# Bias evacuation moved from the Vector engine to the Scalar engine, and next-tile LayerNorm statistics and rsqrt reordered in the batch-boundary slot

A Trainium2 kernel in raw Bass, reviewed for correctness before it was run.

## The reference

~~~python
import numpy as np
import jax
import jax.numpy as jnp
def _softmax(x, axis=-1):
    return jax.nn.softmax(x, axis=axis)
def _gelu(x):
    return jax.nn.gelu(x, approximate=True)
def _silu(x):
    return jax.nn.silu(x)
def _sigmoid(x):
    return jax.nn.sigmoid(x)
def _layernorm(x, axis=-1, eps=1e-05):
    m = jnp.mean(x, axis=axis, keepdims=True)
    v = jnp.var(x, axis=axis, keepdims=True)
    return (x - m) / jnp.sqrt(v + eps)
def _scatter_add(tgt, idx, src, axis=0):
    return tgt.at[idx].add(src)
def _segment_sum(src, seg, n):
    return jax.ops.segment_sum(src, seg, n)
kernel_name = 'mk_xattn_ffn_d1_seqx_r2_da9967'
def setup_inputs(seed: int=0):
    np.random.seed(seed)
    _w = jnp.asarray
    def _rec_inputs():
        import jax
        import jax.numpy as jnp
        _rk = jax.random.key(seed)
        x = 0.0002279 + 0.9999 * jax.random.normal(jax.random.fold_in(_rk, 1), (16, 1024, 512), jnp.float32)
        _lenS = 1024 - jax.random.randint(jax.random.fold_in(_rk, 7), (16,), 0, max(1, 1024 // 4) + 1, jnp.int32)
        _lenS2 = 64 - jax.random.randint(jax.random.fold_in(_rk, 8), (16,), 0, max(1, 64 // 4) + 1, jnp.int32)
        _ctx_1024P = jax.random.normal(jax.random.fold_in(_rk, 11), (16, 16, 512), jnp.float32)
        _ctx_1024c = jax.random.dirichlet(jax.random.fold_in(_rk, 511), 0.3 * jnp.ones((16,), jnp.float32), (16, 64))
        _ctx_1024t = jnp.einsum('bsk,bkd->bsd', _ctx_1024c, _ctx_1024P)
        _ctx_1024t = _ctx_1024t * jax.lax.rsqrt(jnp.mean(jnp.square(_ctx_1024t)) + 1e-12) * 0.953939
        ctx_1024 = -0.000392918 + 0.999932 * (_ctx_1024t + 0.3 * jax.random.normal(jax.random.fold_in(_rk, 611), (16, 64, 512), jnp.float32))
        fside_Bx16_0 = 0.119436 + 0.907674 * jax.random.normal(jax.random.fold_in(_rk, 12), (16, 16), jnp.float32)
        return (x, ctx_1024, fside_Bx16_0)
    x, ctx_1024, fside_Bx16_0 = _rec_inputs()
    def _L0_xattn_setup():
        import jax, jax.numpy as jnp
        import numpy as np
        DIM = 512
        HEADS = 16
        DIM_HEAD = 64
        INNER = HEADS * DIM_HEAD
        EPS = 1e-05
        def layernorm(x, w, b):
            mu = jnp.mean(x, axis=-1, keepdims=True)
            var = jnp.mean(jnp.square(x - mu), axis=-1, keepdims=True)
            return (x - mu) * jax.lax.rsqrt(var + EPS) * w + b
        key = jax.random.key(seed)
        ks = jax.random.split(key, 9)
        b, n1, n2 = (4, 2048, 128)
        x = jax.random.normal(ks[0], (b, n1, DIM), dtype=jnp.float32)
        latents = jax.random.normal(ks[1], (b, n2, DIM), dtype=jnp.float32)
        shift = jax.random.normal(ks[2], (b, HEADS), dtype=jnp.float32)
        scale = jax.random.normal(ks[3], (b, HEADS), dtype=jnp.float32)
        s = 1.0 / np.sqrt(DIM)
        Wq = jax.random.normal(ks[4], (DIM, INNER), dtype=jnp.float32) * s
        Wkv = jax.random.normal(ks[5], (DIM, 2 * INNER), dtype=jnp.float32) * s
        Wout = jax.random.normal(ks[6], (INNER, DIM), dtype=jnp.float32) * (1.0 / np.sqrt(INNER))
        ln1_w = jnp.ones((DIM,), jnp.float32)
        ln1_b = jnp.zeros((DIM,), jnp.float32)
        ln2_w = jnp.ones((DIM,), jnp.float32)
        ln2_b = jnp.zeros((DIM,), jnp.float32)
        return {'x': x, 'latents': latents, 'shift': shift, 'scale': scale, 'ln1_w': ln1_w, 'ln1_b': ln1_b, 'ln2_w': ln2_w, 'ln2_b': ln2_b, 'Wq': Wq, 'Wkv': Wkv, 'Wout': Wout}
    _L0_xattn_all = _L0_xattn_setup()
    _L0_xattn_in = {k: v for k, v in _L0_xattn_all.items() if k in ('ln1_w', 'ln1_b', 'ln2_w', 'ln2_b', 'Wq', 'Wkv', 'Wout')}
    del _L0_xattn_all
    def _L0_ffn_setup():
        import jax, jax.numpy as jnp
        import numpy as np
        D_MODEL = 512
        key = jax.random.key(seed)
        k_x, k_w, k_a1, k_a2 = jax.random.split(key, 4)
        x = jax.random.normal(k_x, (4, 1024, D_MODEL), dtype=jnp.float32)
        weight = jax.random.normal(k_w, (D_MODEL, D_MODEL), dtype=jnp.float32) * 0.02
        aux_weight1 = jax.random.normal(k_a1, (D_MODEL, D_MODEL), dtype=jnp.float32) * 0.02
        aux_weight2 = jax.random.normal(k_a2, (D_MODEL, D_MODEL), dtype=jnp.float32) * 0.02
        bias = jnp.zeros((D_MODEL,), dtype=jnp.float32)
        return {'x': x, 'weight': weight, 'aux_weight1': aux_weight1, 'aux_weight2': aux_weight2, 'bias': bias}
    _L0_ffn_all = _L0_ffn_setup()
    _L0_ffn_in = {k: v for k, v in _L0_ffn_all.items() if k in ('weight', 'aux_weight1', 'aux_weight2', 'bias')}
    del _L0_ffn_all
    return {'x': x, 'ctx_1024': ctx_1024, 'fside_Bx16_0': fside_Bx16_0, 'L0_xattn_ln1_w': _L0_xattn_in['ln1_w'], 'L0_xattn_ln1_b': _L0_xattn_in['ln1_b'], 'L0_xattn_ln2_w': _L0_xattn_in['ln2_w'], 'L0_xattn_ln2_b': _L0_xattn_in['ln2_b'], 'L0_xattn_Wq': _L0_xattn_in['Wq'], 'L0_xattn_Wkv': _L0_xattn_in['Wkv'], 'L0_xattn_Wout': _L0_xattn_in['Wout'], 'L0_ffn_weight': _L0_ffn_in['weight'], 'L0_ffn_aux_weight1': _L0_ffn_in['aux_weight1'], 'L0_ffn_aux_weight2': _L0_ffn_in['aux_weight2'], 'L0_ffn_bias': _L0_ffn_in['bias']}
def reference(x, ctx_1024, fside_Bx16_0, L0_xattn_ln1_w, L0_xattn_ln1_b, L0_xattn_ln2_w, L0_xattn_ln2_b, L0_xattn_Wq, L0_xattn_Wkv, L0_xattn_Wout, L0_ffn_weight, L0_ffn_aux_weight1, L0_ffn_aux_weight2, L0_ffn_bias):
    import jax
    import jax.numpy as jnp
    def _L0_xattn_ref(x, latents, shift, scale, ln1_w, ln1_b, ln2_w, ln2_b, Wq, Wkv, Wout):
        import jax, jax.numpy as jnp
        import numpy as np
        DIM = 512
        HEADS = 16
        DIM_HEAD = 64
        INNER = HEADS * DIM_HEAD
        EPS = 1e-05
        def layernorm(x, w, b):
            mu = jnp.mean(x, axis=-1, keepdims=True)
            var = jnp.mean(jnp.square(x - mu), axis=-1, keepdims=True)
            return (x - mu) * jax.lax.rsqrt(var + EPS) * w + b
        b = x.shape[0]
        xn = layernorm(x, ln1_w, ln1_b)
        ln = layernorm(latents, ln2_w, ln2_b)
        q = ln @ Wq
        kv = xn @ Wkv
        k, v = jnp.split(kv, 2, axis=-1)
        q = q.reshape(b, -1, HEADS, DIM_HEAD)
        k = k.reshape(b, -1, HEADS, DIM_HEAD)
        v = v.reshape(b, -1, HEADS, DIM_HEAD)
        q = q * (1.0 + scale[:, None, :, None]) + shift[:, None, :, None]
        attn_scale = DIM_HEAD ** (-0.5)
        qk = jnp.einsum('bihd,bjhd->bhij', q.astype(jnp.float32), k.astype(jnp.float32)) * attn_scale
        attn = jax.nn.softmax(qk, axis=-1).astype(v.dtype)
        out = jnp.einsum('bhij,bjhd->bihd', attn, v)
        out = out.reshape(b, -1, INNER)
        return out @ Wout
    def _L0_ffn_ref(x, weight, aux_weight1, aux_weight2, bias):
        import jax, jax.numpy as jnp
        import numpy as np
        D_MODEL = 512
        h = jnp.einsum('btc,cd->btd', x, weight)
        h = jnp.einsum('btc,cd->btd', h, aux_weight1)
        h = jnp.einsum('btc,cd->btd', h, aux_weight2)
        return jnp.tanh(h + bias)
    x = x + _L0_xattn_ref(ctx_1024, _layernorm(x, axis=-1), fside_Bx16_0, fside_Bx16_0, L0_xattn_ln1_w, L0_xattn_ln1_b, L0_xattn_ln2_w, L0_xattn_ln2_b, L0_xattn_Wq, L0_xattn_Wkv, L0_xattn_Wout)
    x = x + _L0_ffn_ref(_layernorm(x, axis=-1), L0_ffn_weight, L0_ffn_aux_weight1, L0_ffn_aux_weight2, L0_ffn_bias)
    return x
_drawn_inputs = setup_inputs
def setup_inputs(seed=0):
    import zlib
    import numpy as np
    out = dict(_drawn_inputs(seed))
    spreads = {'L0_xattn_ln1_w': (1.0, 0.2),
     'L0_xattn_ln1_b': (0.0, 0.1),
     'L0_xattn_ln2_w': (1.0, 0.2),
     'L0_xattn_ln2_b': (0.0, 0.1),
     'L0_ffn_bias': (0.0, 0.1)}
    factors = {}
    for name, (base, spread) in spreads.items():
        noise = np.random.default_rng([zlib.crc32(name.encode()), seed]).standard_normal(out[name].shape)
        drawn = base * np.exp(spread * noise) if base else spread * noise
        out[name] = jnp.asarray(drawn.astype(out[name].dtype))
    for name, factor in factors.items():
        out[name] = (out[name] * factor).astype(out[name].dtype)
    return out
~~~

## The kernel before

This version passed the check below.

Parts that the change does not touch are left out, as marked.

~~~python
from contextlib import ExitStack
import numpy as np
import concourse.bass as bass
from concourse import mybir
F32 = mybir.dt.float32
F32R = mybir.dt.float32r
ALU = mybir.AluOpType
ACT = mybir.ActivationFunctionType
AX_X = mybir.AxisListType.X
P = 128
BANK = 512
EPS = 1e-5
B, ROWS, D = 16, 1024, 512
CTX, H, DH = 64, 16, 64
INNER = H * DH
PAIRS = H // 2
DC = D // P
TPB = ROWS // P
T = B * TPB
RING = 4
SCALE = DH ** -0.5
assert DH == CTX == P // 2 and D == BANK and INNER == 2 * BANK and TPB == 8 and TPB % RING == 0
def build(nc, x, x_turned, ctx_rows, fs_cols, ln1_w, ln1_b, ln2_w, ln2_b, wqT, wkv, wout, ffn_wT, aux1T, aux2,
          ffn_bias, ident_in, out):
    kv_scratch = nc.dram_tensor("kv_scratch", (2, PAIRS, P, B, CTX), F32, kind="Internal").ap()
# ... lines 26 to 28 left out
    with ExitStack() as ctx:
        def sb(name, cols, dt=F32):
            return ctx.enter_context(nc.sbuf_tensor(name, [P, cols], dt))
        def sem(name):
            return ctx.enter_context(nc.semaphore(name))
# ... lines 34 to 38 left out
        bd = sb("bd", PAIRS * 2 * P, F32R)
        ku_hi, ku_lo = sb("ku_hi", PAIRS * CTX, F32R), sb("ku_lo", PAIRS * CTX, F32R)
        xT_hi, xT_lo = sb("xT_hi", D, F32R), sb("xT_lo", D, F32R)
        x2T_hi, x2T_lo = sb("x2T_hi", D, F32R), sb("x2T_lo", D, F32R)
        with nc.sbuf_tensor("stage_more", [P, 4 * D], F32) as stage_more:
# ... lines 44 to 74 left out
        take = carve()
        xr = [take(D) for _ in range(RING)]
        S = [take(INNER) for _ in range(2)]
        xT = [take(D) for _ in range(2)]
        hid = take(D)
        bias = take(INNER)
        kvf, kus = take(PAIRS * CTX), take(PAIRS * CTX)
        m_rest_v, m_cross, m_rest_g = ([y[:, i * 2 * P:(i + 1) * 2 * P] for i in range(2)]
                                       for y in (kus, S[0][:, 0:BANK], S[0][:, BANK:INNER]))
        banks = [ctx.enter_context(nc.psum_tensor(f"bank{i}", [P, BANK], F32)) for i in range(8)]
# ... lines 85 to 88 left out
        def at_least(eng, s, n):
            if not isinstance(n, int) or n > 0:
                eng.wait_ge(s, n)
        def passes(eng, ps, pairs, wait_lo=None, last=True):
            n = 0
            for sh, _, mh, ml in pairs:
# ... lines 95 to 102 left out
        RING_W = 5
# ... lines 104 to 107 left out
        WQ, WO = pairs_of(wqT), pairs_of(wout)
# ... lines 109 to 113 left out
        WV_FIRST = len(chunks)
        chunks += [(wk_v[1, k], M_hi, M_lo, k * 1024, "w3") for k in range(4)]
        WQ_FIRST = len(chunks)
        chunks += [(WQ[g], Wq_hi, Wq_lo, g * 1024, "w3") for g in range(4)]
        chunks += [(WO[g], Wo_hi, Wo_lo, g * 1024, "k") for g in range(4)]
        CHUNKS = len(chunks)
        turn_bank, prod_ps = banks[0:4], banks[4:8]
        CTX_TILES = B * CTX // P
# ... lines 122 to 144 left out
        CENTERED = {c: n for n, c in enumerate((4, 5, *range(WQ_FIRST, WQ_FIRST + 4)))}
# ... lines 146 to 161 left out
        def setup_sp(sp):
# ... lines 163 to 182 left out
            for step, i in steps:
# ... lines 184 to 195 left out
                if step == "kv":
                    which, half, p = kv_where(i)
                    sp.wait_ge(s_kvo, i + 1)
                    sp.dma_start(kv_scratch[which, p, :, half * 8:half * 8 + 8, :],
                                 kv_out[i % 2].rearrange("p (b j) -> p b j", b=8)).then_inc(s_kvst[i % 2], 16)
                if step == "k0":
# ... lines 202 to 215 left out
        def setup_pool(pool):
            pool.memset(minus_half[:], -0.5).then_inc(s_const, 1)
            pool.wait_ge(s_const, 1)
            for step, i in steps:
# ... lines 220 to 241 left out
                if step == "x0":
                    pow1(pool, 0)
        def setup_act(act):
            for step, i in steps:
                if step == "split":
# ... lines 247 to 253 left out
                    if gate == "k":
                        act.wait_ge(s_kv, 24)
                    act.copy(hi[:, col:col + 1024], stage[i % RING_W]).then_inc(s_shi, 1)
                if step in sems_of:
                    made, to_hi, _ = sems_of[step]
                    hi, _, ps = evacuated(step, i)
                    act.wait_ge(made, i + 1)
                    act.copy(hi, ps).then_inc(to_hi, 1)
                if step == "kv":
                    act.wait_ge(s_kv, i + 1)
                    at_least(act, s_kvst[i % 2], 16 * (i // 2))
                    act.copy(kv_out[i % 2], prod_ps[i % 4][:]).then_inc(s_kvo, 1)
                if step == "k0":
                    k_prepare_act(act, 0)
        def setup_dve(dve):
            dve.memset(zero_col[:], 0.0).then_inc(s_ones, 1)
            for half in range(2):
                dve.memset(half_ones[half][:].bitcast(F32), 0.0).then_inc(s_ones, 1)
            dve.memset(bd[:].bitcast(F32), 0.0).then_inc(s_ones, 1)
            dve.wait_ge(s_ones, 4)
            for half in range(2):
                dve.memset(half_ones[half][half * DH:(half + 1) * DH, :].bitcast(F32), 1.0).then_inc(s_ones, 1)
            for step, i in steps:
                if step == "stats":
# ... lines 278 to 336 left out
                if step == "x0":
                    ln1_stats(dve, 0, 0)
        def setup_pe(pe):
            for step, i in pe_steps:
# ... lines 341 to 371 left out
                if step == "kv":
                    which, half, p = kv_where(i)
                    if i == 0:
                        pe.wait_ge(s_slo, WV_FIRST)
                    if i == 8:
                        pe.wait_ge(s_slo, WQ_FIRST)
                    if i in (0, 16):
                        pe.wait_ge(s_turn[2], 4 + 4 * half)
                    if i < 4:
                        pe.wait_ge(s_w3[2], i + 1)
# ... lines 382 to 384 left out
                    st = lambda y, k: y[:, k * INNER + p * P:k * INNER + (p + 1) * P]
                    mo = lambda y, k: y[:, k * 1024 + half * BANK:k * 1024 + (half + 1) * BANK]
                    passes(pe, prod_ps[i % 4][:], [(st(w[0], k), st(w[1], k), mo(N_hi, k), mo(N_lo, k))
                                                   for k in range(DC)]).then_inc(s_kv, 1)
        two = lambda name: [sem(f"{name}{i}") for i in range(2)]
        s_xin = [sem(f"s_xin{i}") for i in range(RING)]
        s_xout = [sem(f"s_xout{i}") for i in range(RING)]
        s_kin, s_vin = sem("s_kin"), sem("s_vin")
        s_bn1, s_ag1, s_var1, s_rs1 = (sem(n) for n in ("s_bn1", "s_ag1", "s_var1", "s_rs1"))
# ... lines 394 to 402 left out
        s_n, s_nh, s_nl = sem("s_n"), sem("s_nh"), sem("s_nl")
        s_bi, s_bs = two("s_bi"), sem("s_bs")
        s_ku, s_ks, s_kuh, s_kh, s_kp = (sem(n) for n in ("s_ku", "s_ks", "s_kuh", "s_kh", "s_kp"))
        s_kul = sem("s_kul")
        s_vh, s_vp = sem("s_vh"), sem("s_vp")
        heads = lambda a: a.rearrange("p (h j) -> p h j", j=CTX)
        half_of = lambda a, q: a[:, q * BANK:(q + 1) * BANK]
        H2 = H // 2
        def diag(part, half):
            blocks = bd[half * DH:(half + 1) * DH, :].rearrange("p (q c) -> p q c", c=2 * P)
            return blocks[:, :, part * P + half * CTX:part * P + (half + 1) * CTX]
        def bd_cols(p, part, n=1):
            return bd[:, (2 * p + part) * P:(2 * p + part + n) * P]
        def dense(y, half):
            return y[half * DH:(half + 1) * DH, :].rearrange("p (q j) -> p q j", j=CTX)
        def of_batch(y, b):
            return y[:, bass.ds(b * PAIRS, PAIRS)].unsqueeze(2).to_broadcast([P, PAIRS, CTX])
        def load_x(sp, u, r):
            at_least(sp, s_xout[r], 4 * (u - r) if not isinstance(u, int) else 16 * (u // RING))
            sp.dma_start(xr[r], x_t[bass.ds(u, 1), :, :].rearrange("o p d -> (o p) d")).then_inc(s_xin[r], 16)
        def load_xT(sp, u, r):
# ... lines 424 to 427 left out
        def load_kv(sp, which, b, s):
            src = kv_scratch[which].rearrange("q p b j -> b p q j")[bass.ds(b, 1)].rearrange("o p q j -> (o p) q j")
            sp.dma_start(kvf.rearrange("p (q j) -> p q j", j=CTX), src).then_inc(s, 16)
        def load_k(sp, b):
            at_least(sp, s_vp, b)
# ... lines 433 to 436 left out
        def k_prepare_pool(pool, b):
            pool.wait_ge(s_kin, 16 * b + 16)
            q = lambda a: a.rearrange("p (q j) -> p q j", j=CTX)
            pool.tensor_tensor(q(kus), q(kvf), of_batch(U_fac, b), ALU.mult).then_inc(s_ku, 1)
            pool.wait_ge(s_ku, b + 1)
# ... lines 442 to 445 left out
        def diag_lo(dve, s_hi, s_done, b):
            dve.wait_ge(s_hi, b + 1)
            for half in range(2):
                last = dve.tensor_tensor(diag(1, half), dense(kvf, half), diag(0, half).bitcast(F32), ALU.subtract)
            last.then_inc(s_done, 1)
        def k_prepare_act(act, b):
            at_least(act, s_bi[1], b)
            act.wait_ge(s_ku, b + 1)
            act.copy(ku_hi[:], kus).then_inc(s_kuh, 1)
            at_least(act, s_n, 8 * b)
            act.wait_ge(s_ks, b + 1)
            for half in range(2):
                last = act.copy(diag(0, half), dense(kvf, half))
            last.then_inc(s_kh, 1)
        def v_prepare_act(act, b):
            act.wait_ge(s_vin, 16 * b + 16)
            act.wait_ge(s_m, 16 * b + 16)
            for half in range(2):
                last = act.copy(diag(0, half), dense(kvf, half))
            last.then_inc(s_vh, 1)
        m_where = lambda c: ((c // 2) % 4, 2 * (c // 8) + c % 2)
        in_pairs = lambda a: a.rearrange("p (i n) -> p i n", i=2)
        def m_ps(c, s):
            return fold_ps[c % 4][:].rearrange("p (i s n) -> p i s n", i=2, s=2)[:, :, s, :]
        def m_part(y, c, dt=F32R):
            dc, g = m_where(c)
            col = dc * INNER + g * 2 * P
            return in_pairs(y[:, col:col + 2 * P].bitcast(dt))
        def m_bank_read(pe, b8, c):
            if c % 2:
                pe.wait_ge(s_mlv, b8 + c // 2 + 1)
            else:
                pe.wait_ge(s_mr, 2 * b8 + c + 1)
                pe.wait_ge(s_mq, b8 + c // 2 + 1)
        def fold_m_pe(pe, b8, cs, free=lambda c: None):
            for c in cs:
                if c == 0:
                    pe.wait_ge(s_kp, b8 // 8 + 1)
                if c < 4:
                    free(c)
                else:
                    m_bank_read(pe, b8, c - 4)
                dc, g = m_where(c)
                for i in range(2):
                    p = 2 * g + i
                    st = lambda y: y[:, p * D + dc * P:p * D + (dc + 1) * P]
                    ps = fold_ps[c % 4][:, i * 2 * P:(i + 1) * 2 * P]
                    pe.matmul(ps, st(Wq_hi), bd_cols(p, 0, 2), start=True, stop=False)
                    mm = pe.matmul(ps[:, 0:P], st(Wq_lo), bd_cols(p, 0), start=False, stop=True)
                mm.then_inc(s_m, 1)
        def bias_pe(pe, b8):
            pe.wait_ge(s_kul, b8 // 8 + 1)
            for half in range(2):
                pe.matmul(bias_ps[half][:], half_ones[half][:], ku_hi[:], start=True, stop=False)
                pe.matmul(bias_ps[half][:], half_ones[half][:], ku_lo[:], start=False, stop=True).then_inc(s_bi[half], 1)
        def m_act(act, b8, cs):
            for c in cs:
                act.wait_ge(s_m, 2 * b8 + c + 1)
                if c % 2 == 0:
                    k = c // 2
                    if k >= 2:
                        act.wait_ge(s_mlg, b8 + k - 1)
                    act.copy(in_pairs(m_cross[k % 2]), m_ps(c, 1)).then_inc(s_mq, 1)
                act.copy(m_part(M_hi, c), m_ps(c, 0)).then_inc(s_mh, 1)
        def m_dve(dve, b8, cs):
            for c in cs:
                k = c // 2
                rest = in_pairs((m_rest_v if c % 2 else m_rest_g)[k % 2])
                if c == 1:
                    dve.wait_ge(s_kul, b8 // 8 + 1)
                if k >= 2:
                    dve.wait_ge(s_mlv if c % 2 else s_mlg, b8 + k - 1)
                dve.wait_ge(s_mh, 2 * b8 + c + 1)
                dve.tensor_tensor(rest, m_ps(c, 0), m_part(M_hi, c, F32), ALU.subtract).then_inc(s_mr, 1)
                if c % 2:
                    dve.wait_ge(s_mr, 2 * b8 + c + 1)
                    dve.tensor_tensor(m_part(M_lo, c), m_ps(c, 1), rest, ALU.add).then_inc(s_mlv, 1)
        def m_pool(pool, b8, ks):
            for k in ks:
                pool.wait_ge(s_mr, 2 * b8 + 2 * k + 1)
                pool.wait_ge(s_mq, b8 + k + 1)
                pool.tensor_tensor(m_part(M_lo, 2 * k), in_pairs(m_rest_g[k % 2]), in_pairs(m_cross[k % 2]),
                                   ALU.add).then_inc(s_mlg, 1)
        def fold_n_pe(pe, b8, ps, free):
            pe.wait_ge(s_vp, b8 // 8 + 1)
            for p in ps:
                if p < 4:
                    free(p)
                else:
                    pe.wait_ge(s_nl, b8 + p - 3)
                mo = lambda y: y[:, p * D:(p + 1) * D]
                passes(pe, fold_ps[p % 4][:], [(bd_cols(p, 0), bd_cols(p, 1), mo(Wo_hi), mo(Wo_lo))]).then_inc(s_n, 1)
        def fold_hi(act, b8, cs, produced, done, dst):
            for c in cs:
                act.wait_ge(produced, b8 + c + 1)
                act.copy(dst(c), fold_ps[c % 4][:]).then_inc(done, 1)
        def fold_lo(dve, b8, cs, produced, done, hi, lo):
            for c in cs:
                dve.wait_ge(produced, b8 + c + 1)
                dve.tensor_tensor(lo(c), fold_ps[c % 4][:], hi(c).bitcast(F32), ALU.subtract).then_inc(done, 1)
        def bias_copy(dve, b8):
            for half in range(2):
                dve.wait_ge(s_bi[half], b8 // 8 + 1)
                last = dve.tensor_copy(bias.rearrange("p (q s j) -> p q s j", s=2, j=CTX)[:, :, half, :],
                                       bias_ps[half][:].rearrange("p (q j) -> p q j", j=CTX))
            last.then_inc(s_bs, 1)
        n_cols = lambda y, c: y[:, c * D:(c + 1) * D]
        N_fold = (s_nh, s_nl, lambda c: n_cols(N_hi, c), lambda c: n_cols(N_lo, c))
        def layernorm_stats(dve, src, bn, mv, var, s_bn_, s_ag_, s_var_, s_rs_, u, mul, add, between=None):
            dve.bn_stats(bn[:], src).then_inc(s_bn_, 1)
            dve.wait_ge(s_bn_, u + 1)
            if between:
                between()
            dve.bn_aggr(mv[:], bn[:]).then_inc(s_ag_, 1)
            dve.wait_ge(s_ag_, u + 1)
            at_least(dve, s_rs_, u)
            dve.tensor_scalar(var[:], mv[:, 1:2], mul, add, ALU.mult, ALU.add).then_inc(s_var_, 1)
        def turn(pe, ps, src, s):
            for k in range(4):
                tr = pe.transpose(ps[:, k * P:(k + 1) * P], src[:, k * P:(k + 1) * P], ident[:])
            tr.then_inc(s, 1)
        def ln1_stats(dve, u, r, between=None):
            x_loaded(dve, u, r)
            layernorm_stats(dve, xr[r], bn1, mv1, var1, s_bn1, s_ag1, s_var1, s_rs1, u, 1.0 + EPS,
                            EPS * EPS, between)
        def pow1(pool, u):
            pool.wait_ge(s_var1, u + 1)
            at_least(pool, s_sb[1], u)
            pool.tensor_tensor(rs1[:], var1[:], minus_half[:], ALU.pow).then_inc(s_rs1, 1)
        def xT_split_hi(act, u, r):
            act.wait_ge(s_xT[r], 8 * (u - r) + 16)
            at_least(act, s_sc[1], u)
            act.copy(xT_hi[:], xT[r]).then_inc(s_xTh, 1)
        def xT_split_lo(dve, u, r):
            dve.wait_ge(s_xTh, u + 1)
            at_least(dve, s_sc[1], u)
            dve.tensor_tensor(xT_lo[:], xT[r], xT_hi[:].bitcast(F32), ALU.subtract).then_inc(s_xTl, 1)
        def parts(t, m):
            known = isinstance(t, int)
            return dict(scores=not known or t < T, following=not known or t + 1 < T,
                        attn=not known or 1 <= t <= T, chain=not known or t >= 2,
                        fold_m=m == 7 and (not known or t + 1 < T), fold_n=m == 0 and (not known or t < T),
                        more=not known or t + TPB < T)
        def ended(t, m):
            back = [2]
            if isinstance(t, int):
                back = [] if t < 2 or t == T else [2] if t < T else [3, 2]
            return [(t - k, (m - k) % RING) for k in back]
        def slot_sp(sp, t, m):
            has = parts(t, m)
            if has["more"] and m == 2:
                load_k(sp, (t + 6) // 8)
            if has["chain"]:
                sp.wait_ge(s_y, t - 1)
                r = (m - 2) % RING
                sp.dma_start(out_t[bass.ds(t - 2, 1), :, :].rearrange("o p d -> (o p) d"), xr[r]).then_inc(s_xout[r], 16)
            if not isinstance(t, int) or t + 2 < T:
                load_xT(sp, t + 2, m % 2)
                load_x(sp, t + 2, (m + 2) % RING)
            if has["more"] and m == 5:
                load_v(sp, (t + 3) // 8)
        def slot_pe(pe, t, m):
            has = parts(t, m)
            first = isinstance(t, int) and t == 0
            attn_first = isinstance(t, int) and t == T
            def turn_x2():
                pe.wait_ge(s_x2, t - 1)
                at_least(pe, s_x2Tl, t - 2)
                turn(pe, x2T_ps, xr[(m - 2) % RING], s_x2T)
            if has["scores"]:
                pe.wait_ge(s_xTh, t + 1)
# ... lines 617 to 630 left out
            def chain():
# ... lines 632 to 635 left out
                def before_lo():
                    if has["fold_m"]:
                        fold_m_pe(pe, t + 1, (0, 1), lambda c: pe.wait_ge(s_sb[c], t + 1))
                    pe.wait_ge(s_x2Tl, t - 1)
                passes(pe, F_ps[:], [(st(x2T_hi, k), st(x2T_lo, k), mo(W3_hi, k), mo(W3_lo, k)) for k in range(DC)],
                       before_lo).then_inc(s_f, 1)
            if has["chain"] and not has["scores"] and not attn_first:
                turn_x2()
            if has["fold_m"]:
                pe.wait_ge(s_x2, t - 1)
                bias_pe(pe, t + 1)
            if has["attn"]:
                if m == 1:
                    pe.wait_ge(s_nl, t + 7)
                for q in range(2):
                    pe.wait_ge(s_p[q], t)
                    at_least(pe, s_pTl[q], t - 1)
                    turn(pe, pT_ps[q], half_of(S[(m - 1) % 2], q), s_pT[q])
            if has["chain"] and not attn_first:
                chain()
            if has["attn"]:
                at_least(pe, s_x2, t - 1)
            if first:
                fold_n_pe(pe, t, range(4), lambda c: pe.wait_ge(s_sb[c], t + 1) if c < 2 else None)
            for quarter in range(4):
                if has["fold_m"]:
                    fold_m_pe(pe, t + 1, ((2, 3, 4), (5, 6, 7), (8, 9, 10, 11), (12, 13, 14, 15))[quarter],
                              lambda c: pe.wait_ge(s_pTl[c - 2], t))
                    if quarter == 0:
                        pe.wait_ge(s_bs, t // 8 + 1)
                if has["attn"]:
                    q, ks = quarter // 2, (2 * quarter, 2 * quarter + 1)
                    pe.wait_ge(s_pTh[q], t)
                    for k in ks:
                        for mv in (N_hi, N_lo):
                            pe.matmul(O_ps[:], pT_hi[:, k * P:(k + 1) * P], n_cols(mv, k),
                                      start=(k == 0 and mv is N_hi), stop=False)
                    pe.wait_ge(s_pTl[q], t)
                    for k in ks:
                        mm = pe.matmul(O_ps[:], pT_lo[:, k * P:(k + 1) * P], n_cols(N_hi, k), start=False, stop=(k == 7))
                    if quarter == 3:
                        mm.then_inc(s_o, 1)
            if has["fold_n"]:
                fold_n_pe(pe, t, range(4 * first, 8), lambda c: pe.wait_ge(s_sb[c], t + 1) if c < 2 else None)
            if has["chain"] and attn_first:
                turn_x2()
                chain()
        def slot_act(act, t, m):
            has = parts(t, m)
            first = isinstance(t, int) and t == 0
            attn_first = isinstance(t, int) and t == T
            def exp(q):
                act.wait_ge(s_sub[q], t + 1)
                s = half_of(S[m % 2], q)
                act.activation(s, s, ACT.Exp).then_inc(s_ex[q], 1)
            def x2T_hi_part():
                act.wait_ge(s_x2T, t - 1)
                at_least(act, s_f, t - 2)
                act.copy(x2T_hi[:], x2T_ps[:]).then_inc(s_x2Th, 1)
            if has["chain"] and not attn_first:
                x2T_hi_part()
            if has["attn"]:
                at_least(act, s_o, t - 1)
                for q in range(2):
                    act.wait_ge(s_pT[q], t)
                    act.copy(half_of(pT_hi, q), pT_ps[q][:]).then_inc(s_pTh[q], 1)
            if has["chain"] and attn_first:
                x2T_hi_part()
            if has["scores"]:
                exp(0)
                if has["following"]:
                    xT_split_hi(act, t + 1, (m + 1) % 2)
                if first:
                    fold_hi(act, t, range(4), s_n, s_nh, N_fold[2])
                exp(1)
            if has["fold_n"] and not first:
                v_prepare_act(act, t // 8)
            if has["more"] and m == 4:
                k_prepare_act(act, (t + 4) // 8)
            if has["fold_m"]:
                m_act(act, t + 1, range(10))
            for u, _ in ended(t, m):
                act.wait_ge(s_fb, u + 1)
                act.activation(hid, hid, ACT.Tanh).then_inc(s_th, 1)
            if has["fold_m"]:
                m_act(act, t + 1, range(10, 16))
            if has["fold_n"]:
                fold_hi(act, t, range(4 * first, 8), s_n, s_nh, N_fold[2])
        def slot_dve(dve, t, m):
            has = parts(t, m)
            first = isinstance(t, int) and t == 0
            r2 = (m - 2) % RING
            attn_first = isinstance(t, int) and t == T
            def x2T_lo_part():
                dve.wait_ge(s_x2Th, t - 1)
                at_least(dve, s_f, t - 2)
                dve.tensor_tensor(x2T_lo[:], x2T_ps[:], x2T_hi[:].bitcast(F32), ALU.subtract).then_inc(s_x2Tl, 1)
            def next_tile():
                ln1_stats(dve, t + 1, (m + 1) % RING, lambda: xT_split_lo(dve, t + 1, (m + 1) % 2))
            def pT_lo_part():
                at_least(dve, s_o, t - 1)
                for q in range(2):
                    dve.wait_ge(s_pTh[q], t)
                    dve.tensor_tensor(half_of(pT_lo, q), pT_ps[q][:], half_of(pT_hi, q).bitcast(F32),
                                      ALU.subtract).then_inc(s_pTl[q], 1)
            def add_bias(u):
                dve.wait_ge(s_f, u + 1)
                at_least(dve, s_y, u)
                dve.wait_ge(s_rs2, u + 1)
                dve.scalar_tensor_tensor(out=hid, in0=F_ps[:], scalar=rs2[:, 0:1], in1=ffn_bias_row[:],
                                         op0=ALU.mult, op1=ALU.add).then_inc(s_fb, 1)
            def read_scores(q):
                dve.wait_ge(s_sc[q], t + 1)
                at_least(dve, s_pT[q], t - 1)
                if m == 0 and q == 0:
                    dve.wait_ge(s_bs, t // 8 + 1)
                    dve.wait_ge(s_mlg, t + 8)
                dve.wait_ge(s_rs1, t + 1)
                dve.scalar_tensor_tensor(out=half_of(S[m % 2], q), in0=S_ps[q][:], scalar=rs1[:, 0:1],
                                         in1=half_of(bias, q), op0=ALU.mult, op1=ALU.add).then_inc(s_sb[q], 1)
            def maximum(q):
                dve.wait_ge(s_sb[q], t + 1)
                dve.tensor_reduce(row_max[m % 2][:, q * H2:(q + 1) * H2], heads(half_of(S[m % 2], q)), AX_X,
                                  ALU.max).then_inc(s_mx[q], 1)
            if has["chain"]:
                dve.wait_ge(s_o, t - 1)
                dve.tensor_tensor(xr[r2], O_ps[:], xr[r2], ALU.add).then_inc(s_x2, 1)
                if attn_first:
                    pT_lo_part()
                dve.wait_ge(s_x2, t - 1)
                layernorm_stats(dve, xr[r2], bn2, mv2, var2, s_bn2, s_ag2, s_var2, s_rs2, t - 2, 1.0, EPS,
                                (lambda: read_scores(0)) if has["scores"] else None)
            elif has["scores"]:
                read_scores(0)
            if has["scores"]:
                maximum(0)
            if has["scores"]:
                read_scores(1)
            for u, _ in ended(t, m)[:-1]:
                add_bias(u)
            if has["chain"] and not attn_first:
                x2T_lo_part()
            if first:
                fold_lo(dve, t, range(2), *N_fold)
            if has["scores"]:
                maximum(1)
            if has["attn"] and not attn_first:
                pT_lo_part()
            if has["chain"] and attn_first:
                x2T_lo_part()
            if has["following"] and not has["fold_m"] and not first:
                next_tile()
            if has["fold_n"] and not first:
                diag_lo(dve, s_vh, s_vp, t // 8)
            if has["fold_n"] and first:
                fold_lo(dve, t, range(2, 4), *N_fold)
                xT_split_lo(dve, 1, 1)
                fold_lo(dve, t, range(4, 8), *N_fold)
                ln1_stats(dve, 1, 1)
            if has["fold_m"]:
                bias_copy(dve, t + 1)
                m_dve(dve, t + 1, range(2))
            if has["scores"]:
                for q in range(2):
                    hs = slice(q * H2, (q + 1) * H2)
                    dve.wait_ge(s_ex[q], t + 1)
                    dve.tensor_reduce(row_sum[m % 2][:, hs], heads(half_of(S[m % 2], q)), AX_X, ALU.add).then_inc(s_sum[q], 1)
                    if has["fold_m"]:
                        m_dve(dve, t + 1, range(2 + 2 * q, 4 + 2 * q))
                    dve.wait_ge(s_sum[q], t + 1)
                    dve.reciprocal(row_inv[m % 2][:, hs], row_sum[m % 2][:, hs]).then_inc(s_inv[q], 1)
            for u, _ in ended(t, m)[-1:]:
                add_bias(u)
            if has["more"] and m == 4:
                diag_lo(dve, s_kh, s_kp, (t + 4) // 8)
            if has["fold_m"]:
                m_dve(dve, t + 1, range(6, 10))
                next_tile()
                m_dve(dve, t + 1, range(10, 16))
            if has["fold_n"] and not first:
                fold_lo(dve, t, range(8), *N_fold)
        def slot_pool(pool, t, m):
            has = parts(t, m)
            def by_head(q, row, op, s_wait, s_done):
                s = heads(half_of(S[m % 2], q))
                pool.wait_ge(s_wait[q], t + 1)
                pool.tensor_tensor(s, s, row[m % 2][:, q * H2:(q + 1) * H2].unsqueeze(2).to_broadcast([P, H2, CTX]),
                                   op).then_inc(s_done[q], 1)
            if has["chain"]:
                pool.wait_ge(s_var2, t - 1)
                at_least(pool, s_fb, t - 2)
                pool.tensor_tensor(rs2[:], var2[:], minus_half[:], ALU.pow).then_inc(s_rs2, 1)
            if has["scores"]:
                by_head(0, row_max, ALU.subtract, s_mx, s_sub)
            if has["scores"]:
                by_head(1, row_max, ALU.subtract, s_mx, s_sub)
            if has["following"] and not has["fold_m"]:
                pow1(pool, t + 1)
            if has["fold_m"]:
                m_pool(pool, t + 1, range(1))
            if has["scores"]:
                by_head(0, row_inv, ALU.mult, s_inv, s_p)
            if has["fold_m"]:
                m_pool(pool, t + 1, range(1, 3))
            if has["scores"]:
                by_head(1, row_inv, ALU.mult, s_inv, s_p)
            if has["fold_m"]:
                m_pool(pool, t + 1, range(3, 5))
                pow1(pool, t + 1)
            for u, r2 in ended(t, m):
                pool.wait_ge(s_th, u + 1)
                pool.tensor_tensor(xr[r2], xr[r2], hid, ALU.add).then_inc(s_y, 1)
            if has["fold_m"]:
                m_pool(pool, t + 1, range(5, 8))
            if has["more"] and m == 3:
                k_prepare_pool(pool, (t + 5) // 8)
            if has["more"] and m == 4:
                ku_split_lo(pool, (t + 4) // 8)
        def run(eng, slot):
            for t in range(2):
                slot(eng, t, t)
            with eng.Fori(0, B - 1) as b:
                for j in range(2, TPB + 2):
                    slot(eng, b * TPB + j, j % TPB)
            for t in range(T - 6, T + 2):
                slot(eng, t, t % TPB)
        with nc.Block() as block:
            @block.sync
            def _(sp):
                setup_sp(sp)
                run(sp, slot_sp)
                for r in range(RING):
                    sp.wait_ge(s_xout[r], 16 * (T // RING))
            @block.tensor
            def _(pe):
                setup_pe(pe)
                pe.wait_ge(s_slo, CHUNKS)
                fold_m_pe(pe, 0, range(16))
                pe.wait_ge(s_kvo, 4 * PAIRS)
                bias_pe(pe, 0)
                run(pe, slot_pe)
            @block.scalar
            def _(act):
                setup_act(act)
                xT_split_hi(act, 0, 0)
                m_act(act, 0, range(16))
                v_prepare_act(act, 0)
                run(act, slot_act)
            @block.vector
            def _(dve):
                setup_dve(dve)
                xT_split_lo(dve, 0, 0)
                m_dve(dve, 0, range(16))
                bias_copy(dve, 0)
                diag_lo(dve, s_vh, s_vp, 0)
                run(dve, slot_dve)
            @block.gpsimd
            def _(pool):
                setup_pool(pool)
                m_pool(pool, 0, range(8))
                run(pool, slot_pool)
def kernel(x, ctx_1024, fside_Bx16_0, L0_xattn_ln1_w, L0_xattn_ln1_b, L0_xattn_ln2_w, L0_xattn_ln2_b,
           L0_xattn_Wq, L0_xattn_Wkv, L0_xattn_Wout, L0_ffn_weight, L0_ffn_aux_weight1, L0_ffn_aux_weight2,
           L0_ffn_bias):
    import concourse.bacc as bacc
    from concourse.bass_utils import run_bass_kernel_spmd
    fs_cols = np.ascontiguousarray(
        np.repeat(np.asarray(fside_Bx16_0).reshape(B, PAIRS, 2).transpose(2, 0, 1).reshape(2, 1, B * PAIRS), P // 2, axis=1)
        .reshape(P, B * PAIRS))
    arrays = {
        "x": np.ascontiguousarray(x),
        "x_turned": np.ascontiguousarray(np.asarray(x).reshape(T, P, DC, P).transpose(0, 3, 2, 1).reshape(T, P, D)),
        "ctx_rows": np.ascontiguousarray(np.asarray(ctx_1024).reshape(B * CTX, D)),
        "fs_cols": fs_cols,
        "ln1_w": np.ascontiguousarray(L0_xattn_ln1_w), "ln1_b": np.ascontiguousarray(L0_xattn_ln1_b),
        "ln2_w": np.ascontiguousarray(L0_xattn_ln2_w), "ln2_b": np.ascontiguousarray(L0_xattn_ln2_b),
        "wqT": np.ascontiguousarray(np.asarray(L0_xattn_Wq).T),
        "wkv": np.ascontiguousarray(L0_xattn_Wkv), "wout": np.ascontiguousarray(L0_xattn_Wout),
        "ffn_wT": np.ascontiguousarray(np.asarray(L0_ffn_weight).T),
        "aux1T": np.ascontiguousarray(np.asarray(L0_ffn_aux_weight1).T),
        "aux2": np.ascontiguousarray(L0_ffn_aux_weight2),
        "ffn_bias": np.ascontiguousarray(L0_ffn_bias),
        "ident_in": np.eye(P, dtype=np.float32),
    }
    nc = bacc.Bacc("TRN2", target_bir_lowering=False, num_devices=1)
    args = [nc.dram_tensor(f"{name}_dram", a.shape, mybir.dt.from_np(a.dtype), kind="ExternalInput").ap()
            for name, a in arrays.items()]
    out = nc.dram_tensor("y_dram", (B, ROWS, D), F32, kind="ExternalOutput").ap()
    build(nc, *args, out)
    r = run_bass_kernel_spmd(nc, [{f"{name}_dram": a for name, a in arrays.items()}], core_ids=[0])
    return r.results[0]["y_dram"]
~~~

## The change

The change relieves the Vector engine in the slot where the next batch's weights are folded (m == 7). The two PSUM-to-SBUF bias copies move to the Scalar engine, between the first two `m_act` steps and the rest. The next tile's `ln1_stats` moves earlier and wraps `pT_lo_part`, which then runs between `bn_stats` and `bn_aggr`. GpSimd can then run `pow1` early in every slot, and `xT_split_lo` moves later among the `m_dve` steps.

~~~diff
--- before.py
+++ after.py
@@ -542,12 +542,12 @@
         def fold_lo(dve, b8, cs, produced, done, hi, lo):
             for c in cs:
                 dve.wait_ge(produced, b8 + c + 1)
                 dve.tensor_tensor(lo(c), fold_ps[c % 4][:], hi(c).bitcast(F32), ALU.subtract).then_inc(done, 1)
-        def bias_copy(dve, b8):
+        def bias_copy(act, b8):
             for half in range(2):
-                dve.wait_ge(s_bi[half], b8 // 8 + 1)
-                last = dve.tensor_copy(bias.rearrange("p (q s j) -> p q s j", s=2, j=CTX)[:, :, half, :],
+                act.wait_ge(s_bi[half], b8 // 8 + 1)
+                last = act.copy(bias.rearrange("p (q s j) -> p q s j", s=2, j=CTX)[:, :, half, :],
                                        bias_ps[half][:].rearrange("p (q j) -> p q j", j=CTX))
             last.then_inc(s_bs, 1)
         n_cols = lambda y, c: y[:, c * D:(c + 1) * D]
         N_fold = (s_nh, s_nl, lambda c: n_cols(N_hi, c), lambda c: n_cols(N_lo, c))
@@ -712,9 +712,11 @@
                 v_prepare_act(act, t // 8)
             if has["more"] and m == 4:
                 k_prepare_act(act, (t + 4) // 8)
             if has["fold_m"]:
-                m_act(act, t + 1, range(10))
+                m_act(act, t + 1, range(2))
+                bias_copy(act, t + 1)
+                m_act(act, t + 1, range(2, 10))
             for u, _ in ended(t, m):
                 act.wait_ge(s_fb, u + 1)
                 act.activation(hid, hid, ACT.Tanh).then_inc(s_th, 1)
             if has["fold_m"]:
@@ -729,10 +731,8 @@
             def x2T_lo_part():
                 dve.wait_ge(s_x2Th, t - 1)
                 at_least(dve, s_f, t - 2)
                 dve.tensor_tensor(x2T_lo[:], x2T_ps[:], x2T_hi[:].bitcast(F32), ALU.subtract).then_inc(s_x2Tl, 1)
-            def next_tile():
-                ln1_stats(dve, t + 1, (m + 1) % RING, lambda: xT_split_lo(dve, t + 1, (m + 1) % 2))
             def pT_lo_part():
                 at_least(dve, s_o, t - 1)
                 for q in range(2):
                     dve.wait_ge(s_pTh[q], t)
@@ -778,23 +778,24 @@
             if first:
                 fold_lo(dve, t, range(2), *N_fold)
             if has["scores"]:
                 maximum(1)
-            if has["attn"] and not attn_first:
+            if has["fold_m"]:
+                ln1_stats(dve, t + 1, (m + 1) % RING, pT_lo_part)
+            elif has["attn"] and not attn_first:
                 pT_lo_part()
             if has["chain"] and attn_first:
                 x2T_lo_part()
             if has["following"] and not has["fold_m"] and not first:
-                next_tile()
+                ln1_stats(dve, t + 1, (m + 1) % RING, lambda: xT_split_lo(dve, t + 1, (m + 1) % 2))
             if has["fold_n"] and not first:
                 diag_lo(dve, s_vh, s_vp, t // 8)
             if has["fold_n"] and first:
                 fold_lo(dve, t, range(2, 4), *N_fold)
                 xT_split_lo(dve, 1, 1)
                 fold_lo(dve, t, range(4, 8), *N_fold)
                 ln1_stats(dve, 1, 1)
             if has["fold_m"]:
-                bias_copy(dve, t + 1)
                 m_dve(dve, t + 1, range(2))
             if has["scores"]:
                 for q in range(2):
                     hs = slice(q * H2, (q + 1) * H2)
@@ -808,11 +809,11 @@
                 add_bias(u)
             if has["more"] and m == 4:
                 diag_lo(dve, s_kh, s_kp, (t + 4) // 8)
             if has["fold_m"]:
-                m_dve(dve, t + 1, range(6, 10))
-                next_tile()
-                m_dve(dve, t + 1, range(10, 16))
+                m_dve(dve, t + 1, range(6, 12))
+                xT_split_lo(dve, t + 1, (m + 1) % 2)
+                m_dve(dve, t + 1, range(12, 16))
             if has["fold_n"] and not first:
                 fold_lo(dve, t, range(8), *N_fold)
         def slot_pool(pool, t, m):
             has = parts(t, m)
@@ -828,9 +829,9 @@
             if has["scores"]:
                 by_head(0, row_max, ALU.subtract, s_mx, s_sub)
             if has["scores"]:
                 by_head(1, row_max, ALU.subtract, s_mx, s_sub)
-            if has["following"] and not has["fold_m"]:
+            if has["following"]:
                 pow1(pool, t + 1)
             if has["fold_m"]:
                 m_pool(pool, t + 1, range(1))
             if has["scores"]:
@@ -840,9 +841,8 @@
             if has["scores"]:
                 by_head(1, row_inv, ALU.mult, s_inv, s_p)
             if has["fold_m"]:
                 m_pool(pool, t + 1, range(3, 5))
-                pow1(pool, t + 1)
             for u, r2 in ended(t, m):
                 pool.wait_ge(s_th, u + 1)
                 pool.tensor_tensor(xr[r2], xr[r2], hid, ALU.add).then_inc(s_y, 1)
             if has["fold_m"]:
@@ -878,16 +878,16 @@
             def _(act):
                 setup_act(act)
                 xT_split_hi(act, 0, 0)
                 m_act(act, 0, range(16))
+                bias_copy(act, 0)
                 v_prepare_act(act, 0)
                 run(act, slot_act)
             @block.vector
             def _(dve):
                 setup_dve(dve)
                 xT_split_lo(dve, 0, 0)
                 m_dve(dve, 0, range(16))
-                bias_copy(dve, 0)
                 diag_lo(dve, s_vh, s_vp, 0)
                 run(dve, slot_dve)
             @block.gpsimd
             def _(pool):
~~~

## The check

The check is the build for the chip, then a run in the instruction-level simulator with its race detector on. The run must end, and the outputs must be finite and agree with the reference within bounds. The ways it can end:

A. it passes
B. a data race: two accesses to the same memory (SBUF, PSUM or DRAM) that nothing orders, a PSUM bank conflict among them
C. a semaphore race: a wait that different increments can meet, or an increment or clear that is not ordered with a wait and can change what the wait sees
D. deadlock or hang: instructions wait on each other for ever, whether the build finds the cycle, the simulator stops, or the run times out
E. NaN or inf turns up in an output or on the way
F. wrong values: finite, but they differ from the reference by more than the check allows
G. a read of memory that was never written or still holds another tile's data, or an access out of bounds
H. the build refuses the kernel: no space, an operand or instruction that the hardware rules do not allow, or a check of the builder such as low-precision accumulation
I. the chip stops the program with an error

## The review, before the run

**Bias PSUM banks (least trust).** `bias_pe` fills two whole banks. The bank map is not shown, but the waits give it away.
- `fold_ps[0..3]` are the score and pT banks, because they are freed by `s_sb` and `s_pTl`. `x2T_ps`, `F_ps` and `O_ps` take three more, which leaves one spare.
- The second bias bank must therefore be shared. `pe.wait_ge(s_x2, t - 1)` just before `bias_pe(pe, t + 1)` is the wait that frees `O_ps`, and an `s_bs` wait stands just before the `O_ps` matmuls.
- It cannot be `F_ps`, `x2T_ps` or pT, since PE writes those, or they are still being read, without any `s_bs` wait.

So PE must not start the attention matmuls into `O_ps` until the bias copy has read that bank.

The guard is `pe.wait_ge(s_bs, t // 8 + 1)`. Take t = 7. `bias_copy(0)` in setup makes `s_bs` 1, and the copy for batch 1 (`b8 = 8`) raises it to 2. PE waits for 7 // 8 + 1 = 1, which has held since slot 0. In the loop t = 8b + 7, so PE waits for b + 1 and needs b + 2. The wait is always one short and orders nothing.

Before the change another path covered it. DVE ran `bias_copy` ahead of `m_dve(dve, t + 1, range(2))`. PE's `fold_m_pe` at c = 4 calls `m_bank_read(b8, 0)`, which waits `s_mr >= 2*b8 + 1`, an increment that came after the copy in DVE order.

Now ACT runs `m_act(range(2))`, then `bias_copy`, then `m_act(range(2, 10))`. Apart from the `s_bs` guard, PE's waits in quarter 0 before its first `O_ps` matmul are these:
- `s_pTl[0]` and `s_pTl[1]`, from DVE;
- `s_mr` for c = 0, which follows only `s_mh` for c = 0;
- `s_mq` for k = 0, which ACT raises before the copy;
- `s_pTh[0]`, also raised before the copy.

None follows the ACT copy. The first one that does is in quarter 1: c = 6 waits for `s_mr` of c = 2 and `s_mq` of k = 1. The quarter 0 matmuls, starting with `start=True`, are therefore unordered against ACT's read of the same bank. The PSUM page of the Trainium skill says a TensorE write and a ScalarE read of one bank and quadrant must be kept apart by software. The race occurs at t = 7, 15, …, 119.

**`bias` in SBUF: safe.** ACT overwrites it after `exp(1)`, which waits `s_sub[1] >= t+1`. That follows `s_mx[1]`, which follows `s_sb[1]`, so both `read_scores` calls have finished. The next reader at m == 0 waits `s_bs >= t//8 + 1`, which is correct there.

**Setup copy: safe.** PE runs `bias_pe(pe, 0)` after `s_slo`, `s_kvo` and the folds. The first `O_ps` write at t = 1 needs `s_p`, which descends from `read_scores` waiting on `s_bs`.

**Early `ln1_stats`: safe.** Tile t+1 was requested in SP slot t-1. `at_least(dve, s_rs1, u)` needs `pow1` of tile t, which `read_scores` already required. `pT_lo_part` needs ACT's pT copies, which ACT makes before its exps, and `s_o`, which DVE has already waited for in this slot.

**Early `pow1`: safe.** It waits `s_var1 >= t+2`, whose DVE path needs nothing later from GpSimd. `at_least(pool, s_sb[1], u)` protects `rs1`.

**Scratch in `S[0]` and `kus`: safe.** ACT has waited `s_pT` before `m_cross`; `s_kul` guards `kus`; `s_mlg >= t+8` guards the reuse of `S[0]`.

**Deadlock in `m_dve(6..11)`: none found.** c = 10 needs `s_mlg` of b8 + 4, from `m_pool` k = 3, which needs `s_mr` of c = 6. ACT's Tanh needs `s_fb`, issued before that group.

**Semaphores, shapes, numerics.** `s_bs` still rises once per batch from one engine. The copied views are unchanged, fp32 on both sides. The new ACT reads never touch unwritten memory.

Chances: A 7%, B 85%, C 2%, D 2%, E 0.5%, F 2%, G 0.5%, H 0.5%, I 0.5%.

Forecast: B

## The result

The version failed with a data race.

~~~text
PsumBankConflict: PSUM bank conflict (core 0): PE WRITE(bank6) and the earlier Activation READ(bank6) both use PSUM bank 6, partitions 0-31, and nothing orders them: the earlier instruction is Activation instruction #166 and engine PE is only synchronized with Activation instructions through #164. Two engines may not access one 2048-byte PSUM bank within the same 32-partition quadrant at the same time, reads included and whether or not their bytes overlap (here partitions 0-127 on Activation and 0-127 on PE): the bank is one single-ported RAM per partition and the hardware does not arbitrate. On trn2 the NEFF runs to completion and NRT reports TRAINIUM_NC_ERROR_TYPE_PSUM_COLLISION (NRT_EXEC_COMPLETED_WITH_ERR, code 1004), a colliding read can return corrupted data and a colliding Activation or DVE write is mostly dropped; measured for every pairing of a PE write, an Activation read or write and a DVE read or write in one block, clean across quadrants and across banks. Order the two with a semaphore wait, or put them on different banks. (neuron-cc's scheduler fences such pairs, in a pass concourse does not run; Tile serializes the accesses to each PSUM bank.)
Prior Instruction I-3219 : ACT TensorCopy wait:S[s_bi0]>=R[Activation_tmp_3136] out=[dt.float32@area_set+5632:[[7680, 128], [128, 8], [1, 64]]] in=[dt.float32@bank6_set:[[512, 128], [1, 512]]] 
Current Instruction I-1779 :  PE Matmult wait:S[s_pTh0]>=R[PE_tmp_1570] out=[dt.float32@bank6_set:[[512, 128], [1, 512]]] in=[dt.float32r@N_hi_set:[[4096, 128], [1, 512]], dt.float32r@pT_hi_set:[[1024, 128], [1, 128]]] start_tensor_calc=True stop_tensor_calc=False tile_size=(128, 128) tile_position=(0, 0) 
~~~

## The repair

A later version passed the same check. Against the failing version:

~~~diff
--- before.py
+++ after.py
@@ -656,19 +656,19 @@
             if has["attn"]:
                 at_least(pe, s_x2, t - 1)
             if first:
                 fold_n_pe(pe, t, range(4), lambda c: pe.wait_ge(s_sb[c], t + 1) if c < 2 else None)
             for quarter in range(4):
                 if has["fold_m"]:
                     fold_m_pe(pe, t + 1, ((2, 3, 4), (5, 6, 7), (8, 9, 10, 11), (12, 13, 14, 15))[quarter],
                               lambda c: pe.wait_ge(s_pTl[c - 2], t))
                     if quarter == 0:
-                        pe.wait_ge(s_bs, t // 8 + 1)
+                        pe.wait_ge(s_bs, (t + 1) // 8 + 1)
                 if has["attn"]:
                     q, ks = quarter // 2, (2 * quarter, 2 * quarter + 1)
                     pe.wait_ge(s_pTh[q], t)
                     for k in ks:
                         for mv in (N_hi, N_lo):
                             pe.matmul(O_ps[:], pT_hi[:, k * P:(k + 1) * P], n_cols(mv, k),
                                       start=(k == 0 and mv is N_hi), stop=False)
                     pe.wait_ge(s_pTl[q], t)
                     for k in ks:
~~~

## Why

**The fault.** `bias_pe` writes `bias_ps[0]` and `bias_ps[1]`, and `bias_copy` empties them. The tool shows both sides of the conflict on bank 6. The Activation copy carries the wait on `s_bi0` and writes a `[128, 8], [1, 64]` pattern, so it is the half 0 copy of `bias_copy`. The PE instruction reads `N_hi` and `pT_hi`, waits on `s_pTh0` and has start set and stop clear. That is the first matmul of quarter 0 into `O_ps`. So `bias_ps[0]` and `O_ps` are the same bank.

**The guard that never held.** The line meant to keep them apart is `pe.wait_ge(s_bs, t // 8 + 1)`. `s_bs` rises by one per batch: setup makes it 1, and the copy for batch 1, made in slot t = 7, makes it 2. At t = 7 the wait asks for 7 // 8 + 1 = 1, which already holds. In general t = 8b + 7 asks for b + 1 where b + 2 is needed.

**Why the earlier version passed.** DVE ran `bias_copy(dve, t + 1)` directly before `m_dve(dve, t + 1, range(2))`. On PE, quarter 0 includes c = 4, whose `m_bank_read` waits `s_mr, 2 * b8 + c + 1` with c = 0, which is 17 at b8 = 8. Setup gave 16, so the 17th increment is DVE's first subtraction after the copy. That wait ordered PE behind the copy by accident.

**What the change removed.** ACT now runs `m_act(act, t + 1, range(2))`, then `bias_copy`, then the rest. The last ACT instruction that `s_mr` for c = 0 proves finished is the `M_hi` copy of c = 0. After it come the `M_hi` copy of c = 1 and then the half 0 bias copy. If the detector numbers instructions in this order, those are #164, #165 and #166, which agrees with "only synchronized with Activation instructions through #164" and an earlier instruction #166. `s_mq` for k = 0 and `s_pTh[0]` are raised earlier still. The first PE wait that follows the ACT copies is in quarter 1, at c = 6, which needs ACT's work on c = 2. The quarter 0 matmuls precede it.

**The repair.** One line changes: `pe.wait_ge(s_bs, (t + 1) // 8 + 1)`. At t = 7 it asks for 2, which only the new `bias_copy` can supply. The increment sits on the second copy, after the half 0 copy on the same engine, so both reads are behind it. This cures the race, because PE now truly waits before the first `O_ps` write.

It adds no cycle. `bias_copy` needs `s_bi`, from `bias_pe`, and the two `m_act` steps just before it need the c = 0 and 1 folds. PE issues all of these before the corrected wait, and the version with it ran to the end.

**What has nothing to do with it.** The wrapping of `pT_lo_part` inside `ln1_stats`, the earlier `pow1`, the later `xT_split_lo`, the new `m_dve` ranges and the setup copy on ACT all stay in the passing version.

**Not settled.** The message does not name the trip. By the code the same gap exists at t = 7, 15, …, 119, but one report is shown. The bank of `bias_ps[1]` is not shown. No timing is shown, so whether the two accesses overlapped in simulated time is unknown.

## On a chip

Yes, the fault is real on a chip whenever the two accesses overlap. The Trainium skill's PSUM page says a TensorE write against a ScalarE read of one bank and quadrant raises `PSUM_COLLISION` (status 1004) and that colliding reads mostly return wrong data. By the code, if the matmul lands first without overlap, ACT would copy attention sums into `bias` for the next batch; how often either happens was not run.

## The review in hindsight

The review named the bank, the two engines, the wait and the letter. The deciding step was to put numbers into the existing guard: "PE waits for 7 // 8 + 1 = 1, which has held since slot 0". It then asked what had really ordered the two before, found `s_mr` for c = 0 behind DVE's copy, and checked the PE waits it listed ahead of the first `O_ps` matmul against ACT's new order. The tool's "through #164" fits that list.

The bank map was among the lines left out. The review inferred that a bias bank is `O_ps` from `pe.wait_ge(s_x2, t - 1)` before `bias_pe` and from where the `s_bs` wait stands. The inference was right. It could not say which half was shared. Its phrase "The second bias bank must therefore be shared" reads as half 1, while the message shows half 0 on bank 6. This changes nothing in the argument, since both copies come after the last ACT step that PE waits for ahead of the quarter 0 matmuls.

## What to carry to other kernels

When an instruction moves to another engine, list every wait that kept other engines behind it, and check which of them can still be met only after it has run in the new engine's program order. A wait that stands in the right place may be dead: compute its threshold in the slot where it matters and compare it with the count already reached. Here the threshold was one batch short, and an unrelated semaphore of the old engine had done the work until the move. For PSUM, apply this by bank and quadrant, reads included.
